# A change to a kernel

A Trainium2 kernel in raw Bass. Each change is traced through the code before it is run; then its result is given, and at the end why.

## The inputs

From the reference program:

~~~python
kernel_name = 'mk_adaln_d1_jaxref_r4_50fd78'
~~~

The reference program's inputs, by name, type and shape:

~~~text
L0_attn_x: float32 [8, 1024, 256]
L0_attn_W_q: float32 [256, 256]
L0_attn_W_k: float32 [256, 256]
L0_attn_W_v: float32 [256, 256]
L0_attn_W_o: float32 [256, 256]
L0_attn_W_down_kv: float32 [256, 64]
L0_attn_W_up_k: float32 [64, 256]
L0_attn_W_up_v: float32 [64, 256]
L0_ffn_w_gate: float32 [704, 256]
L0_ffn_w_up: float32 [704, 256]
L0_ffn_w_down: float32 [256, 704]
L0_c: float32 [8, 256]
L0_wmod: float32 [256, 1536]
~~~

## The kernel

This version passes the check below. Parts that the changes do not touch are left out, as marked.

~~~python
from contextlib import ExitStack
import concourse.bass as bass
from concourse import mybir
F32 = mybir.dt.float32
BF16 = mybir.dt.bfloat16
U32 = mybir.dt.uint32
ALU = mybir.AluOpType
ACT = mybir.ActivationFunctionType
AX = mybir.AxisListType
P = 128
B, S, D = 8, 1024, 256
H, HD, DL = 16, 16, 64
FF = 704
FP4_BLOCK = 16
EPS = 1e-5
DC = D // P
TILES = S // P
HALF = 512
UH = 4
UNITS = H // UH
TERMS = 6
KROWS = TERMS * HD
Q_TERMS = (0, 0, 1, 1, 0, 2)
K_TERMS = (0, 1, 0, 1, 2, 0)
Q_LOW, Q_UP, K_LOW, K_UP = range(4)
VW = 32
ROWS = KROWS + 3
TOEPLITZ = 2 * S - P
QUANT_STEPS = 10
MAGIC_ROOT = (2.0 ** 22 / 6.0) ** 0.5
MAGIC_BASE = 2.0 ** 24 / 3.0
IC = -(-FF // P)
# ... lines 33 to 38 stand in the diff
    st = ctx.enter_context(ExitStack())
    def sb(name, shape, dt):
        return st.enter_context(nc.sbuf_tensor(name, shape, dt))
    def sem(name):
        return st.enter_context(nc.semaphore(name))
    c_cols = sb("c_cols", [P, DC, B], F32)
    wmod_lo = sb("wmod_lo", [P, DC, 2 * D], F32)
    wk = sb("wk", [P, DC, D], F32)
    wv = sb("wv", [P, DC, D], F32)
    wkv = sb("wkv", [P, DC, D], F32)
    wkv_t = sb("wkv_t", [P, DC, D], F32)
    wd = sb("wd", [P, DC, DL], F32)
    mod_ps = st.enter_context(nc.psum_tensor("mod_ps", [P, HALF], F32))
    turn_ps = st.enter_context(nc.psum_tensor("turn_ps", [P, HALF], F32))
    down_ps = st.enter_context(nc.psum_tensor("down_ps", [P, HALF], F32))
# ... lines 54 to 76 left out
    def _(pe):
# ... lines 78 to 91 left out
        for r in range(DC):
            for k in range(DC):
                mm = pe.matmul(down_ps[:, r * DL:(r + 1) * DL], wkv_t[:, k, r * P:(r + 1) * P], wd[:, k, :],
# ... lines 95 to 97 left out
    def _(dve):
        dve.wait_ge(weights_in, 16 * 8)
        nc.vector.tensor_tensor(wkv[:], wk[:], wv[:], ALU.add).then_inc(wkv_sum, 1)
# ... lines 101 to 103 left out
        nc.vector.tensor_scalar(keep["mod_cols"][:, n:2 * n], mod_ps[:, n:2 * n], 1.0, None,
                                ALU.add).then_inc(setup_done, 1)
# ... lines 106 to 108 left out
        nc.vector.tensor_copy(keep["wkvd"][:].rearrange("p k n -> p (k n)"),
                              down_ps[:, 0:DC * DL]).then_inc(setup_done, 1)
        nc.vector.tensor_scalar(keep["wq_s"][:], keep["wq"][:], float(D) ** -0.5, None, ALU.mult).then_inc(setup_done, 1)
        dve.wait_ge(setup_done, 4)
    st.close()
def project_stage(nc, ctx, t, keep):
    st = ctx.enter_context(ExitStack())
    TH = HALF // P
    BLOCKS = 8
    RING = 8
    def sb(name, shape, dt):
        return st.enter_context(nc.sbuf_tensor(name, shape, dt))
    def sem(name):
        return st.enter_context(nc.semaphore(name))
# ... lines 123 to 131 left out
    rows = sb("rows", [P, 2, S], F32)
    full = sb("full", [P, RING, HALF], F32)
    rest = sb("rest", [P, RING, HALF], F32)
    parts = sb("parts", [P, RING, 3, HALF], BF16)
    v_out = [sb(f"v_out{i}", [P, TH, H, VW], F32) for i in range(2)]
    xt_ps = st.enter_context(nc.psum_tensor("xt_ps", [P, DC, HALF], F32))
    q_ps = st.enter_context(nc.psum_tensor("q_ps", [P, DC, HALF], F32))
    lat_ps = st.enter_context(nc.psum_tensor("lat_ps", [P, HALF], F32))
    v_ps = st.enter_context(nc.psum_tensor("v_ps", [P, HALF], F32))
    k_ps = st.enter_context(nc.psum_tensor("k_ps", [P, DC, HALF], F32))
    rows_loaded, v_preset, toeplitz_loaded = sem("rows_loaded"), sem("v_preset"), sem("toeplitz_loaded")
    x_loaded = [sem(f"x_loaded{i}") for i in range(2)]
    stats_done, aggr_done, var_ready, rstd_ready, xhat_ready = (
        sem("stats_done"), sem("aggr_done"), sem("var_ready"), sem("rstd_ready"), sem("xhat_ready"))
# ... lines 146 to 158 left out
    def _(sp):
        sp.dma_start(rows[:], t["decay_rows"]).then_inc(rows_loaded, 16)
# ... lines 161 to 199 left out
    def _(dve):
# ... lines 201 to 203 left out
        dve.wait_ge(rows_loaded, 16)
        def statistics(b, hf):
# ... lines 206 to 210 left out
            dve.wait_ge(rows_loaded, 16)
# ... lines 212 to 215 left out
            nc.vector.tensor_scalar(var_eps[:], mean_var[:, :, 1], EPS, None, ALU.add).then_inc(var_ready, 1)
        def normalise(b, hf):
            h = 2 * b + hf
            dve.wait_ge(rstd_ready, h + 1)
            for i in range(TH):
                op = nc.vector.tensor_scalar(xhat[hf][:, i, :], x_in[hf][:, i, :], mean_var[:, i, 0:1],
                                             rstd[:, i:i + 1], ALU.subtract, ALU.mult)
# ... lines 223 to 225 left out
        def splits(b, hf):
            h = 2 * b + hf
            def scaled(n):
# ... lines 229 to 231 left out
                op = nc.vector.tensor_tensor(full[:, n % RING, :], source[:, chunk, :],
                                             rows[:, version ^ tensor, hf * HALF:(hf + 1) * HALF], ALU.mult)
# ... lines 234 to 237 left out
            def without_high(n):
                dve.wait_ge(high_ready, BLOCKS * h + n + 1)
                nc.vector.tensor_tensor(rest[:, n % RING, :], full[:, n % RING, :], parts[:, n % RING, 0, :],
                                        ALU.subtract).then_inc(rest_ready, 1)
            for n in range(BLOCKS + 1):
                if n < BLOCKS:
                    scaled(n)
# ... lines 245 to 260 left out
    def _(pool):
# ... lines 262 to 265 left out
        for i in range(2):
            nc.gpsimd.memset(v_out[i][:, :, :, HD:HD + 1], 1.0).then_inc(v_preset, 1)
        pool.wait_ge(v_preset, 5)
        def inverse_std(h):
            pool.wait_ge(var_ready, h + 1)
            nc.gpsimd.tensor_tensor(rstd[:], var_eps[:], minus_half[:], ALU.pow).then_inc(rstd_ready, 1)
# ... lines 272 to 336 left out
    def _(act):
# ... lines 338 to 355 left out
        def copy_latent(b, hf):
            h = 2 * b + hf
            act.wait_ge(lat_ready, h + 1)
            nc.scalar.activation(lat_t[hf][:], lat_ps[0:DL, :], ACT.Copy).then_inc(lat_copied, 1)
        def copy_v(b, hf):
            h = 2 * b + hf
            act.wait_ge(v_free[hf], 16 * UNITS * (b + 1))
            for i, bank in enumerate((v_ps, lat_ps)):
                act.wait_ge(v_ready, 2 * h + i + 1)
                nc.scalar.activation(
                    v_out[hf][:, 2 * i:2 * i + 2, :, 0:HD],
                    bank[:].rearrange("p (t h c) -> p t h c", t=2, h=H), ACT.Copy).then_inc(v_copied, 1)
            act.wait_ge(v_copied, 2 * (h + 1))
            act.sem_inc(lat_free, 1)
        def high(b, hf, n):
# ... lines 371 to 373 left out
            nc.scalar.activation(parts[:, n % RING, 0, :], full[:, n % RING, :], ACT.Copy).then_inc(high_ready, 1)
        def middle(b, hf, n):
            act.wait_ge(rest_ready, BLOCKS * (2 * b + hf) + n + 1)
            nc.scalar.activation(parts[:, n % RING, 1, :], rest[:, n % RING, :], ACT.Copy).then_inc(middle_ready, 1)
# ... lines 378 to 395 left out
def load_stack(sp, t, dst, terms, b, u, version, loaded):
    for n, part in enumerate(terms):
        sp.dma_start(dst[n * HD:(n + 1) * HD],
                     t["splits"][b, version, part, u * UH * HD:(u + 1) * UH * HD, :].rearrange(
                         "(h d) s -> d h s", d=HD)).then_inc(loaded, 16)
def attend_stage(nc, ctx, t, w):
    st = ctx.enter_context(ExitStack())
# ... lines 403 to 411 left out
    RING = 3
# ... lines 413 to 415 left out
    def sb(name, shape, dt):
        return st.enter_context(nc.sbuf_tensor(name, shape, dt))
    def sem(name):
        return st.enter_context(nc.semaphore(name))
# ... lines 420 to 438 left out
    max_ps = st.enter_context(nc.psum_tensor("max_ps", [P, 2, S], F32))
    score_ps = st.enter_context(nc.psum_tensor("score_ps", [P, RING, HALF], F32))
    pv_ps = st.enter_context(nc.psum_tensor("pv_ps", [P, HALF], F32))
# ... lines 442 to 493 left out
    def _(sp):
# ... lines 495 to 513 left out
        def load_shift(unit, hf):
# ... lines 515 to 517 left out
            sp.dma_start(shift[:, hf], t["max_whole"].rearrange("(h c) q -> h (c q)", c=TILES)[
                :, hf * HALF:(hf + 1) * HALF].unsqueeze(0).broadcast_to([P, UH, HALF])).then_inc(shift_loaded[hf], 16)
        def store_out(unit, hf):
            b, u, n = unit // UNITS, unit % UNITS, 2 * unit + hf
            queries = slice(hf * HALF, (hf + 1) * HALF)
            sp.wait_ge(out_copied, n + 1)
            for h in range(UH):
                sp.dma_start(t["attn_t"][b, u * UH + h, :, queries],
                             out_t[h * VW:h * VW + HD, n % OUTS, :]).then_inc(out_stored[n % OUTS], 16)
            sp.dma_start(t["sums"][b, u * UH:(u + 1) * UH, queries],
                         out_t[HD:P:VW, n % OUTS, :]).then_inc(out_stored[n % OUTS], 16)
# ... lines 529 to 556 left out
        full = FF // P
        for dst, src in ((w["wdn"][:], t["w_down"].rearrange("(k p) n -> p k n", p=P)),
                         (w["wgu"][:, 0:full, :], t["w_gate"][0:full * P, :].rearrange("(k p) n -> p k n", p=P)),
                         (w["wgu"][0:LAST_I, full, :], t["w_gate"][full * P:FF, :]),
                         (w["wgu"][LAST_I:P, full, :], t["w_up"][0:P - LAST_I, :]),
                         (w["wgu"][:, full + 1:GC, :], t["w_up"][P - LAST_I:FF, :].rearrange("(k p) n -> p k n", p=P))):
# ... lines 563 to 569 left out
    def _(pool):
# ... lines 571 to 576 left out
        def decay_diagonal(unit, g):
# ... lines 578 to 581 left out
            nc.gpsimd.tensor_tensor(diag[:, g % 2], diag[:, g % 2], diag_decay[:].unsqueeze(1).broadcast_to([P, UH, P]),
                                    ALU.mult).then_inc(diag_decayed, 1)
# ... lines 584 to 606 left out
    def _(pe):
# ... lines 608 to 630 left out
        def scores(b, u, g, h):
# ... lines 632 to 638 left out
            ks = slice(kb * P, (kb + 1) * P)
# ... lines 640 to 649 left out
        def diagonals(b, u, g):
            unit, kb = UNITS * b + u, g % TILES
            ks = slice(kb * P, (kb + 1) * P)
# ... lines 653 to 705 left out
    def _(act):
        def copy_out(unit, hf):
# ... lines 708 to 711 left out
            nc.scalar.activation(out_t[:, n % OUTS, :], pv_ps[:], ACT.Copy).then_inc(out_copied, 1)
# ... lines 713 to 722 left out
        def copy_diagonal(b, u, g):
# ... lines 724 to 727 left out
            nc.scalar.activation(diag[:, g % 2].rearrange("p h n -> p (h n)"), score_ps[:, at % RING, :],
                                 ACT.Copy).then_inc(ring_drained, 1)
        def copy_turned(unit):
# ... lines 731 to 736 left out
            nc.scalar.activation(max_turned[:], bank[0:3 * UH * TILES, 0:P // 2].bitcast(BF16),
                                 ACT.Copy).then_inc(max_turn_copied, 1)
            nc.scalar.activation(max_whole[:], bank[0:UH * TILES, P:2 * P], ACT.Copy).then_inc(max_turn_copied, 1)
# ... lines 740 to 774 left out
    def _(dve):
        nc.vector.tensor_copy(ident_bf[:], w["ident"][:]).then_inc(ident_ready, 1)
        dve.wait_ge(const_loaded, 16)
        def maxima(b, u, i):
# ... lines 779 to 782 left out
            nc.vector.tensor_tensor_reduce(unread[:, i % 2, :], max_ps[:, i % 2, :], toeplitz[:, at:at + S],
                                           1.0, -3.0e38, ALU.mult, ALU.max,
                                           row_max[:, u % 2, i:i + 1]).then_inc(maxima_done, 1)
        def split_maxima(b, u, part):
            unit, whole = UNITS * b + u, row_max[:, u % 2]
            if part == 0:
                dve.wait_ge(maxima_done, MAX_TILES * (unit + 1))
                nc.vector.tensor_copy(max_parts[:, 0, :], whole).then_inc(max_parts_ready, 1)
            elif part == 1:
# ... lines 792 to 801 left out
        def decay_diagonal(b, u, g):
            dve.wait_ge(ring_drained, ring_at["diagonal", UNITS * b + u, g] + 1)
            nc.vector.tensor_tensor(diag[:, g % 2], diag[:, g % 2], diag_decay[:].unsqueeze(1).broadcast_to([P, UH, P]),
                                    ALU.mult).then_inc(late_decayed, 1)
# ... lines 806 to 851 left out
def by_block(v):
    return v.unsqueeze(2).broadcast_to([P, v.shape[-1], FP4_BLOCK])
def quantise_step(nc, step, x, buf, scale_part):
    width = x.shape[-1]
    n = width // FP4_BLOCK
    amax, scale, inverse, lowered = (scale_part[:, i, 0:n] for i in range(4))
# ... lines 858 to 860 left out
    if step == 1:
        return nc.vector.tensor_scalar(scale, amax, 1.0 / 6.0, 1e-12, ALU.mult, ALU.max)
    if step == 2:
        return nc.vector.reciprocal(inverse, scale)
    if step == 3:
        return nc.vector.tensor_scalar(lowered, inverse, 1.0 - 2.0 ** -24, None, ALU.mult)
    if step == 4:
        return nc.vector.tensor_tensor(in_blocks(unit_x), in_blocks(x), by_block(lowered), ALU.mult)
    if step == 5:
        return nc.vector.tensor_scalar(magic.bitcast(U32), unit_x.bitcast(U32), 0x7F800000, None, ALU.bitwise_and)
    if step == 6:
        return nc.vector.tensor_scalar(magic, magic, 1.0, 1.5 * 2.0 ** 22, ALU.max, ALU.mult)
    if step == 7:
        return nc.vector.tensor_tensor(unit_x, unit_x, magic, ALU.add)
    if step == 8:
        return nc.vector.tensor_tensor(unit_x, unit_x, magic, ALU.subtract)
    return nc.vector.tensor_tensor(in_blocks(x), in_blocks(unit_x), by_block(scale), ALU.mult)
def scale_step(nc, step, x, unit_x, scale_part, floor):
    n = x.shape[-1] // FP4_BLOCK
    amax, scale, inverse = (scale_part[:, i, 0:n] for i in range(3))
    if step == 0:
        return nc.vector.tensor_reduce(amax, in_blocks(x), AX.X, ALU.max, apply_absolute_value=True)
    if step == 1:
        return nc.vector.scalar_tensor_tensor(scale, amax, 1.0 / 6.0, floor[:, 0:n], ALU.mult, ALU.max)
    if step == 2:
# ... lines 886 to 891 stand in the diff
        return st.enter_context(nc.sbuf_tensor(name, shape, dt))
    def sem(name):
        return st.enter_context(nc.semaphore(name))
    wmod_hi = w["wmod_hi"]
    mod = sb("mod", [B, 4, D], F32)
    sign = sb("sign", [B, 2, D], F32)
# ... lines 898 to 929 stand in the diff
            for k in range(DC):
                mm = pe.matmul(mod_ps[0:B, j, :], w["silu_c"][:, k, :],
                               wmod_hi[:, k, 2 * j:2 * j + 2, :].rearrange("p a n -> p (a n)"),
                               start=(k == 0), stop=(k == DC - 1))
        mm.then_inc(mod_ready, 1)
        n = 0
        for i in range(IC):
            r = P if i < IC - 1 else LAST_I
            if n >= 2:
                pe.wait_ge(w_copied, n - 1)
            for k in range(DC):
                mm = pe.transpose(turn_ps[0:r, n % 2, k * P:(k + 1) * P], wdn[:, k, i * P:i * P + r], w["ident"][:])
            mm.then_inc(w_turned, 1)
            n += 1
        for k, j0 in GU_GROUPS:
            pe.wait_ge(w_copied, n - 1)
            for j in range(j0, min(j0 + 4, GC)):
                mm = pe.transpose(turn_ps[:, n % 2, (j - j0) * P:(j - j0 + 1) * P], wgu[:, j, k * P:(k + 1) * P],
# ... lines 948 to 971 stand in the diff
            act.wait_ge(w_turned, n + 1)
            nc.scalar.activation(wd_t[0:r, i, :], turn_ps[0:r, n % 2, 0:D], ACT.Copy).then_inc(w_copied, 1)
            n += 1
        for k, j0 in GU_GROUPS:
            j1 = min(j0 + 4, GC)
            act.wait_ge(w_turned, n + 1)
# ... lines 978 to 987 stand in the diff
        nc.vector.tensor_copy(mod[:, 2, :], mod_ps[0:B, 1, 0:D]).then_inc(mod_step, 1)
        dve.wait_ge(mod_step, 1)
        nc.vector.tensor_scalar(sign[:], sign[:], -1.0, None, ALU.add).then_inc(mod_step, 1)
        nc.vector.tensor_scalar(mod[:, 3, :], mod_ps[0:B, 1, D:2 * D], -1.0, -1.0, ALU.mult, ALU.add).then_inc(mod_step, 1)
        dve.wait_ge(mod_step, 4)
# ... lines 993 to 1013 stand in the diff
    N = B * TILES
    NORM_ATTENTION = 0
    PROJECT = NORM = 1
    MODULATE = 2
    ROUND_INPUT = 3
    TURN_INPUT = 4
    GATE_UP = 5
    HIDDEN = 6
    TURN_HIDDEN = 7
    DOWN = STORE = 8
    assert DOWN == STORE <= TILES
    def sb(name, shape, dt):
# ... lines 1026 to 1035 stand in the diff
    mean_var = sb("mean_var2", [P, 2], F32)
    var_eps = sb("var_eps2", [P, 1], F32)
    minus_half = sb("minus_half2", [P, 1], F32)
    rstd = sb("rstd2", [P, 1], F32)
    centred = sb("centred", [P, D], F32)
    normed = sb("normed", [P, D], F32)
    floor = sb("floor", [P, FF // FP4_BLOCK], F32)
    magic_base = sb("magic_base", [P, 1], F32)
    scaled = sb("scaled", [P, D], F32)
    h2 = [sb(f"h2_{i}", [P, D], F32) for i in range(4)]
    silu = sb("silu", [P, FF], F32)
    hid = [sb(f"hid{i}", [P, FF], F32) for i in range(2)]
    hid_t = [sb(f"hid_t{i}", [P, IC, P], F32) for i in range(2)]
    hid_buf = [[sb(f"hid_buf{i}{n}", [P, FF], F32) for n in "um"] for i in range(2)]
    hid_scale = [sb(f"hid_scale{i}", [P, 3, FF // FP4_BLOCK], F32) for i in range(2)]
    h2_buf = [[sb(f"h2_buf{i}{n}", [P, D], F32) for n in "um"] for i in range(2)]
    h2_scale = [sb(f"h2_scale{i}", [P, 3, D // FP4_BLOCK], F32) for i in range(2)]
    y_out = [sb(f"y_out{i}", [P, D], F32) for i in range(2)]
    gu_ps = st.enter_context(nc.psum_tensor("gu_ps", [P, 3 * HALF], F32))
    turn_ps = st.enter_context(nc.psum_tensor("fturn_ps", [P, HALF], F32))
# ... lines 1056 to 1062 stand in the diff
    ln_step, var_ready, rstd_ready, normed_ready, scaled_ready, h2_ready = (
        sem("ln_step"), sem("var_ready2"), sem("rstd_ready2"), sem("normed_ready"), sem("scaled_ready"), sem("h2_ready"))
    h2_step, h2_done, h2_turned, gu_ready, silu_ready = (
        sem("h2_step"), sem("h2_done"), sem("h2_turned"), sem("gu_ready"), sem("silu_ready"))
    hid_ready, hid_step, hid_rounded, hid_done = sem("hid_ready"), sem("hid_step"), sem("hid_rounded"), sem("hid_done")
    centred_ready, h2_squared, h2_magic, hid_squared, hid_magic = (
# ... lines 1069 to 1074 stand in the diff
    block = st.enter_context(nc.Block())
    def tile_at(b, i, lag):
        b, i = b + (i - lag) // TILES, (i - lag) % TILES
        return None if isinstance(b, int) and not 0 <= b < B else (b, i)
    def run(iteration):
        for i in range(TILES):
            iteration(0, i)
        for b in range(1, B):
            for i in range(TILES):
                iteration(b, i)
        for i in range(max(DOWN, STORE)):
            iteration(B, i)
    @block.sync
    def _(sp):
        def load(b, i):
            n = TILES * b + i
# ... lines 1091 to 1126 stand in the diff
            pe.wait_ge(hid_done, TILES * b + i + 1)
            pe.wait_ge(hid_copied, 2 * (TILES * b + i))
            for c in range(IC):
                rows = P if c < IC - 1 else LAST_I
                mm = pe.transpose(hid_ps[0:rows, c * P:(c + 1) * P], hid[i % 2][:, c * P:c * P + rows], w["ident"][:])
            mm.then_inc(hid_turned, 1)
        def turn_input(b, i):
            n = TILES * b + i
            pe.wait_ge(h2_done, n + 1)
            pe.wait_ge(turned_copied, n)
            for k in range(DC):
                mm = pe.transpose(turn_ps[:, k * P:(k + 1) * P], h2[i % 4][:, k * P:(k + 1) * P],
                                  w["ident"][:])
# ... lines 1140 to 1149 left out
        def iteration(b, i):
            if tile_at(b, i, PROJECT):
                project(*tile_at(b, i, PROJECT))
            if tile_at(b, i, DOWN):
                down(*tile_at(b, i, DOWN))
            if tile_at(b, i, TURN_INPUT):
                turn_input(*tile_at(b, i, TURN_INPUT))
            if tile_at(b, i, TURN_HIDDEN):
                turn_hidden(*tile_at(b, i, TURN_HIDDEN))
            if tile_at(b, i, GATE_UP):
                gate_up(*tile_at(b, i, GATE_UP))
        run(iteration)
    @block.scalar
    def _(act):
        for i in range(2):
            act.sem_inc(y_free[i], 16)
        def copy_turned(b, i):
            act.wait_ge(h2_turned, TILES * b + i + 1)
            nc.scalar.activation(turned[i % 2][:].rearrange("p k n -> p (k n)"), turn_ps[:, 0:DC * P],
                                 ACT.Copy).then_inc(turned_copied, 1)
# ... lines 1170 to 1176 left out
        def normalise(b, i):
            n = TILES * b + i
            act.wait_ge(centred_ready, n + 1)
            act.wait_ge(rstd_ready, n + 1)
            if n > 0:
                act.wait_ge(scaled_ready, n)
            nc.scalar.activation(normed[:], centred[:], ACT.Copy, scale=rstd[:]).then_inc(normed_ready, 1)
        def input_magic(b, i):
            n = TILES * b + i
            unit_x, magic = h2_buf[i % 2]
            act.wait_ge(preset, 3)
# ... lines 1188 to 1203 left out
        def copy_hidden(b, i):
            n = TILES * b + i
            act.wait_ge(hid_turned, n + 1)
            full = IC - 1
            nc.scalar.activation(hid_t[i % 2][:, 0:full, :].rearrange("p c n -> p (c n)"),
                                 hid_ps[:, 0:full * P], ACT.Copy).then_inc(hid_copied, 1)
            nc.scalar.activation(hid_t[i % 2][0:LAST_I, full, :], hid_ps[0:LAST_I, full * P:(full + 1) * P],
                                 ACT.Copy).then_inc(hid_copied, 1)
# ... lines 1212 to 1214 left out
        def iteration(b, i):
            if tile_at(b, i, MODULATE):
                normalise(*tile_at(b, i, MODULATE))
            if tile_at(b, i, TURN_INPUT):
                copy_turned(*tile_at(b, i, TURN_INPUT))
            if tile_at(b, i, ROUND_INPUT):
                input_magic(*tile_at(b, i, ROUND_INPUT))
            if tile_at(b, i, HIDDEN):
                hidden_magic(*tile_at(b, i, HIDDEN))
            if tile_at(b, i, TURN_HIDDEN):
                copy_hidden(*tile_at(b, i, TURN_HIDDEN))
            if tile_at(b, i, NORM):
                centre(*tile_at(b, i, NORM))
            if tile_at(b, i, GATE_UP):
                silu_gate(*tile_at(b, i, GATE_UP))
            if tile_at(b, i, STORE):
                store(*tile_at(b, i, STORE))
        run(iteration)
        for i in range(2):
            act.wait_ge(y_free[i], 16 * (1 + N // 2))
    @block.gpsimd
    def _(pool):
        nc.gpsimd.memset(minus_half[:], -0.5).then_inc(preset, 1)
        pool.wait_ge(preset, 1)
        nc.gpsimd.memset(floor[:], 1e-12).then_inc(preset, 1)
# ... lines 1240 to 1245 stand in the diff
            if not (isinstance(b, int) and n < 2):
                pool.wait_ge(projected, n - 1)
            pool.wait_ge(tile_loaded[i % 4], count)
            nc.gpsimd.tensor_tensor(attn[i % 2][:], attn_in[i % 4][:], inverse_in[i % 4][:],
                                    ALU.mult).then_inc(attn_ready, 1)
        def inverse_std(b, i):
            pool.wait_ge(var_ready, TILES * b + i + 1)
            nc.gpsimd.tensor_tensor(rstd[:], var_eps[:], minus_half[:], ALU.pow).then_inc(rstd_ready, 1)
        def modulate(b, i):
            n = TILES * b + i
            count, turned_count = held(pool, n + 1), held(pool, n - 3)
            pool.wait_ge(preset, 1)
# ... lines 1258 to 1267 stand in the diff
            nc.gpsimd.tensor_tensor(in_blocks(h2[i % 4][:]), in_blocks(h2_buf[i % 2][0][:]),
                                    by_block(h2_scale[i % 2][:, 1, :]), ALU.mult).then_inc(h2_done, 1)
        def hidden_product(b, i):
            n = TILES * b + i
            unit_x, magic = hid_buf[i % 2]
            pool.wait_ge(hid_step, HID_STEPS * (n + 1))
            nc.gpsimd.tensor_tensor(unit_x[:], unit_x[:], magic[:], ALU.subtract).then_inc(hid_rounded, 1)
            pool.wait_ge(hid_rounded, n + 1)
# ... lines 1276 to 1287 stand in the diff
                hidden_product(*tile_at(b, i, HIDDEN))
        run(iteration)
    @block.vector
    def _(dve):
        dve.sem_inc(down_free, 1)
        def residual(b, i):
            n = TILES * b + i
            dve.wait_ge(projected, n + 1)
            nc.vector.tensor_tensor(x1[i][:], out_ps[:, 0:D], res_in[i % 4][:], ALU.add).then_inc(x1_ready, 1)
        def statistics(b, i, step):
            n = TILES * b + i
            if step == 0:
                dve.wait_ge(x1_ready, n + 1)
                nc.vector.bn_stats(stats[:], x1[i][:]).then_inc(ln_step, 1)
            elif step == 1:
                count = held(dve, 2 * n + 1)
                dve.wait_ge(preset, 3)
                if n > 0:
                    dve.wait_ge(centred_ready, n)
                dve.wait_ge(ln_step, count)
                nc.vector.bn_aggr(mean_var[:], stats[:]).then_inc(ln_step, 1)
            else:
                dve.wait_ge(ln_step, 2 * n + 2)
                nc.vector.tensor_scalar(var_eps[:], mean_var[:, 1:2], EPS, None, ALU.add).then_inc(var_ready, 1)
        def round_input(b, i, step):
            n = TILES * b + i
            unit_x, magic = h2_buf[i % 2]
            if step == 0:
                dve.wait_ge(preset, 3)
                dve.wait_ge(h2_ready, n + 1)
                if n >= 2:
                    dve.wait_ge(h2_done, n - 1)
            else:
                dve.wait_ge(h2_step, H2_STEPS * n + step)
            if step < 4:
                op = scale_step(nc, step, h2[i % 4][:], unit_x[:], h2_scale[i % 2], floor)
            elif step == 4:
                dve.wait_ge(h2_magic, n + 1)
                op = nc.vector.tensor_tensor(unit_x[:], unit_x[:], magic[:], ALU.add)
# ... lines 1327 to 1329 left out
        def hidden(b, i):
# ... lines 1331 to 1334 left out
            nc.vector.tensor_tensor(hid[i % 2][:], gu_ps[:, FF:GU], silu[:], ALU.mult).then_inc(hid_ready, 1)
        def round_hidden(b, i, step):
            n = TILES * b + i
            unit_x, magic = hid_buf[i % 2]
            if step == 0:
                dve.wait_ge(hid_ready, n + 1)
            else:
                dve.wait_ge(hid_step, HID_STEPS * n + step)
            if step < 4:
                op = scale_step(nc, step, hid[i % 2][:], unit_x[:], hid_scale[i % 2], floor)
            else:
                dve.wait_ge(hid_magic, n + 1)
                op = nc.vector.tensor_tensor(unit_x[:], unit_x[:], magic[:], ALU.add)
            op.then_inc(hid_step, 1)
        def residual_out(b, i):
            n = TILES * b + i
# ... lines 1351 to 1356 stand in the diff
                hidden(*now_hidden)
            for step in range(4):
                if now_input:
                    round_input(*now_input, step)
                if now_hidden:
                    round_hidden(*now_hidden, step)
            if now_norm:
                residual(*now_norm)
                statistics(*now_norm, 0)
                statistics(*now_norm, 1)
            if now_input:
                round_input(*now_input, 4)
            if now_norm:
                statistics(*now_norm, 2)
            if now_input:
                round_input(*now_input, 5)
            if now_hidden:
# ... lines 1374 to 1379 stand in the diff
                 ident, decay_rows, toeplitz, diag_decay, out, stages="spaf"):
    t = {"x": x, "wq": wq, "wk": wk, "wv": wv, "wo": wo, "w_down_kv": w_down_kv, "w_up_k": w_up_k,
         "w_up_v": w_up_v, "w_gate": w_gate, "w_up": w_up, "w_down": w_down, "c": c, "wmod": wmod,
         "ident": ident, "decay_rows": decay_rows, "toeplitz": toeplitz,
         "diag_decay": diag_decay, "out": out}
    t["splits"] = nc.dram_tensor("splits", (B, 4, 3, D, S), BF16, kind="Internal").ap()
# ... lines 1386 to 1391 stand in the diff
        def sb(stack, name, shape, dt=F32):
            return stack.enter_context(nc.sbuf_tensor(name, shape, dt))
        w = {"ident": sb(ctx, "ident_sb", [P, P]), "silu_c": sb(ctx, "silu_c", [P, DC, B]),
             "wgu": sb(ctx, "wgu", [P, GC, D]), "wdn": sb(ctx, "wdn", [P, DC, FF]),
             "wmod_hi": sb(ctx, "wmod_hi", [P, DC, 4, D])}
        with ExitStack() as middle:
            w["first_low"] = [sb(middle, n + "_low0", [P, UH, S], BF16) for n in "qk"]
            w["first_low_loaded"] = middle.enter_context(nc.semaphore("low_loaded0"))
            w["toeplitz"] = sb(middle, "toeplitz_sb", [P, TOEPLITZ])
            with ExitStack() as front:
                keep = dict(w)
                for name, shape in {"wq": [P, DC, D], "wq_s": [P, DC, D], "wup_k": [DL, D], "wup_v": [DL, D],
                                    "wkvd": [P, DC, DL], "mod_cols": [P, 2 * DC * B]}.items():
                    keep[name] = sb(front, name + "_sb", shape)
                if "s" in stages:
                    setup_stage(nc, ctx, t, keep)
                if "p" in stages:
                    project_stage(nc, ctx, t, keep)
# ... lines 1410 to 1418 stand in the diff
_INS = ["L0_attn_x", "L0_attn_W_q", "L0_attn_W_k", "L0_attn_W_v", "L0_attn_W_o", "L0_attn_W_down_kv",
        "L0_attn_W_up_k", "L0_attn_W_up_v", "L0_ffn_w_gate", "L0_ffn_w_up", "L0_ffn_w_down", "L0_c", "L0_wmod"]
def constants():
    import numpy as np
    decay = float(np.float32(0.01))
    centred = np.arange(S) - S / 2.0
    rows = np.exp(decay * np.stack([-centred, centred]))
    ahead = np.arange(TOEPLITZ)[None, :] - (S - P) - np.arange(P)[:, None]
    behind = np.arange(P)[:, None] - np.arange(P)[None, :]
    return {
        "ident": np.eye(P, dtype=np.float32),
        "decay_rows": np.ascontiguousarray(np.broadcast_to(rows.astype(np.float32), (P, 2, S))),
# ... lines 1431 to 1433 left out
def kernel(**inputs):
# ... lines 1435 to 1441 left out
    for name, a in named.items():
        arrays[f"in_{name}"] = a
        args.append(nc.dram_tensor(f"in_{name}", a.shape, _mybir.dt.from_np(a.dtype), kind="ExternalInput").ap())
    out = nc.dram_tensor("out_0", (B, S, D), F32, kind="ExternalOutput").ap()
# ... lines 1446 to 1448 left out
~~~

## The check

Each version is built for the chip and then run in the instruction-level simulator with its race detector on. The run must end, and the outputs must be finite and agree with the reference within bounds. A version can fail by a data race, a semaphore race, a deadlock, NaN or inf, wrong values, a read of memory that it has not written, or a refusal by the build. The simulator fills memory that was never written with NaN and refuses most reads of bytes that still belong to an earlier tile. The race detector takes semaphore waits and drains, with what follows from them, as order. Queue order serves between TensorE's matmuls and transposes, except in the row-tile case below; on another engine it does not order a compute instruction's write after an earlier compute instruction's read, whatever the distance. It also counts as data races, when nothing orders them, two engines on one PSUM bank and 32-partition quadrant, reads included; two matmuls from different row tiles of one tiling mode into one bank and quadrant; and two Pool instructions in which different Q7 cores both read or both write the same 16 partitions, the cores being counted from each operand's start partition. A wait on an engine's compute instruction covers its earlier compute instructions. Most reads of SBUF or PSUM bytes last written under another tensor's name are refused, padding included.

## Change 1, to the kernel above

~~~diff
--- before.py
+++ after.py
@@ -33,6 +33,7 @@
 LAST_I = FF - (IC - 1) * P
 GU = 2 * FF
 GC = GU // P
+READY = 4
 def held(eng, value):
     return value if isinstance(value, int) else eng.compute_val(value)
 def setup_stage(nc, ctx, t, keep):
@@ -886,6 +887,17 @@
         return nc.vector.reciprocal(inverse, scale)
     return nc.vector.scalar_tensor_tensor(in_blocks(unit_x), in_blocks(x), 1.0 - 2.0 ** -24, by_block(inverse),
                                           ALU.mult, ALU.mult)
+def load_attention(sp, t, w, b, i):
+    sp.dma_start(w["attn_in"][i % 4][:], t["attn_t"][b, :, :, i * P:(i + 1) * P].rearrange(
+        "(k h) d s -> (h d) k s", k=DC)).then_inc(w["tile_loaded"][i % 4], 16)
+def load_inverse(sp, t, w, b, i):
+    heads = H // DC
+    for k in range(DC):
+        sp.dma_start(w["inverse_in"][i % 4][:, k, :], t["inverse"][
+            b, k * heads:(k + 1) * heads, i * P:(i + 1) * P].unsqueeze(1).broadcast_to([heads, HD, P])
+                     ).then_inc(w["tile_loaded"][i % 4], 16)
+def load_residual(sp, t, w, b, i):
+    sp.dma_start(w["res_in"][i % 4][:], t["x"][b, i * P:(i + 1) * P, :]).then_inc(w["tile_loaded"][i % 4], 16)
 def feed_setup_stage(nc, ctx, t, w):
     st = ctx.enter_context(ExitStack())
     def sb(name, shape, dt):
@@ -898,32 +910,41 @@
     size = sb("size", [B, 2, D], F32)
     select = sb("select", [B, B, P], F32)
     wgu, wdn = w["wgu"], w["wdn"]
-    wd_t = sb("wd_t", [P, IC, D], F32)
-    wo = sb("wo", [P, DC, D], F32)
+    wd_t, wo = w["wd_t"], w["wo"]
     sums = sb("sums", [P, S], F32)
     inverse = sb("inverse", [P, S], F32)
-    row_ps = st.enter_context(nc.psum_tensor("row_ps", [P, 2, 2, HALF], F32))
+    row_ps = st.enter_context(nc.psum_tensor("row_ps", [P, 2, HALF], F32))
     mod_ps = st.enter_context(nc.psum_tensor("wmod_ps", [P, 2, HALF], F32))
     turn_ps = st.enter_context(nc.psum_tensor("wturn_ps", [P, 2, HALF], F32))
     wo_loaded = sem("wo_loaded")
     select_ready, mod_ready, mod_step, rows_ready, rows_copied = (
         sem("select_ready"), sem("mod_ready"), sem("mod_step"), sem("rows_ready"), sem("rows_copied"))
-    w_turned, w_copied, gated = sem("w_turned"), sem("w_copied"), sem("gated")
+    w_turned, w_copied, gated, padded = sem("w_turned"), sem("w_copied"), sem("gated"), sem("padded")
+    mod_stored = sem("mod_stored")
     sums_loaded, sums_inverted, inverse_stored = sem("sums_loaded"), sem("sums_inverted"), sem("inverse_stored")
     block = st.enter_context(nc.Block())
-    MOD_STEPS, SCALINGS = 6, 3
+    MOD_STEPS = 6
     GU_GROUPS = [(k, j) for k in range(DC) for j in range(0, GC, 4)]
     @block.sync
     def _(sp):
         sp.dma_start(sums[:], t["sums"].rearrange("b h s -> (b h) s")).then_inc(sums_loaded, 16)
         sp.dma_start(wo[:], t["wo"].rearrange("(k p) n -> p k n", p=P)).then_inc(wo_loaded, 16)
+        for i in range(READY):
+            load_attention(sp, t, w, 0, i)
+            load_residual(sp, t, w, 0, i)
         sp.wait_ge(sums_inverted, 1)
         sp.dma_start(t["inverse"].rearrange("b h s -> (b h) s"), inverse[:]).then_inc(inverse_stored, 16)
+        sp.wait_ge(mod_step, MOD_STEPS)
+        sp.dma_start(t["mod"], mod[:]).then_inc(mod_stored, 16)
         sp.wait_ge(inverse_stored, 16)
+        for i in range(READY):
+            load_inverse(sp, t, w, 0, i)
+        sp.wait_ge(mod_stored, 16)
     @block.gpsimd
     def _(pool):
         nc.gpsimd.tensor_copy(select[:], w["ident"][0:B, 0:B].unsqueeze(2).broadcast_to([B, B, P])
                               ).then_inc(select_ready, 1)
+        nc.gpsimd.memset(wd_t[LAST_I:P, IC - 1, :], 0.0).then_inc(padded, 1)
     @block.tensor
     def _(pe):
         for j in range(2):
@@ -948,24 +969,14 @@
                                   w["ident"][:])
             mm.then_inc(w_turned, 1)
             n += 1
-        def rows(b):
-            if b >= 2:
-                pe.wait_ge(gated, SCALINGS * (b - 1))
-                pe.wait_ge(rows_copied, b - 1)
-            for j in range(2):
-                mm = pe.matmul(row_ps[:, b % 2, j, :], select[:, b, :],
-                               mod[:, 2 * j:2 * j + 2, :].rearrange("p a n -> p (a n)"), start=True, stop=True)
-            mm.then_inc(rows_ready, 1)
         pe.wait_ge(mod_step, MOD_STEPS)
         pe.wait_ge(select_ready, 1)
-        for b in range(B):
-            rows(b)
+        for j in range(2):
+            mm = pe.matmul(row_ps[:, j, :], select[:, 0, :],
+                           mod[:, 2 * j:2 * j + 2, :].rearrange("p a n -> p (a n)"), start=True, stop=True)
+        mm.then_inc(rows_ready, 1)
     @block.scalar
     def _(act):
-        def copy_rows(b):
-            act.wait_ge(rows_ready, b + 1)
-            nc.scalar.activation(w["rows"][:, b].rearrange("p a n -> p (a n)"), row_ps[:, b % 2, 1, :],
-                                 ACT.Copy).then_inc(rows_copied, 1)
         n = 0
         for i in range(IC):
             r = P if i < IC - 1 else LAST_I
@@ -978,10 +989,14 @@
             nc.scalar.activation(w["wgu_t"][:, k, j0 * P:j1 * P], turn_ps[:, n % 2, 0:(j1 - j0) * P],
                                  ACT.Copy).then_inc(w_copied, 1)
             n += 1
-        for b in range(B):
-            copy_rows(b)
+        act.wait_ge(rows_ready, 1)
+        nc.scalar.activation(w["rows"][:, 0, 2:4].rearrange("p a n -> p (a n)"), row_ps[:, 1, :],
+                             ACT.Copy).then_inc(rows_copied, 1)
+        act.wait_ge(rows_copied, 1)
     @block.vector
     def _(dve):
+        dve.wait_ge(sums_loaded, 16)
+        nc.vector.reciprocal(inverse[:], sums[:]).then_inc(sums_inverted, 1)
         dve.wait_ge(mod_ready, 1)
         gates = mod_ps[0:B, 0, :].rearrange("p (a n) -> p a n", a=2)
         nc.vector.tensor_scalar(sign[:], gates, 0.0, 2.0, ALU.is_ge, ALU.mult).then_inc(mod_step, 1)
@@ -993,21 +1008,15 @@
         nc.vector.tensor_tensor(size[:], gates, sign[:], ALU.mult).then_inc(mod_step, 1)
         dve.wait_ge(mod_step, 5)
         nc.vector.scalar_tensor_tensor(mod[:, 0:2, :], size[:], 0.25, sign[:], ALU.max, ALU.mult).then_inc(mod_step, 1)
-        dve.wait_ge(sums_loaded, 16)
-        nc.vector.reciprocal(inverse[:], sums[:]).then_inc(sums_inverted, 1)
         dve.wait_ge(wo_loaded, 16)
         dve.wait_ge(w_copied, IC)
-        full = IC - 1
-        for b in range(B):
-            dve.wait_ge(rows_ready, b + 1)
-            ga, gb = row_ps[:, b % 2, 0, 0:D], row_ps[:, b % 2, 0, D:2 * D]
-            nc.vector.tensor_tensor(w["wo_g"][:, b], wo[:], ga.unsqueeze(1).broadcast_to([P, DC, D]),
-                                    ALU.mult).then_inc(gated, 1)
-            nc.vector.tensor_tensor(w["wd_g"][:, b, 0:full], wd_t[:, 0:full, :],
-                                    gb.unsqueeze(1).broadcast_to([P, full, D]), ALU.mult).then_inc(gated, 1)
-            nc.vector.tensor_tensor(w["wd_g"][0:LAST_I, b, full], wd_t[0:LAST_I, full, :], gb[0:LAST_I],
-                                    ALU.mult).then_inc(gated, 1)
-        dve.wait_ge(gated, SCALINGS * B)
+        dve.wait_ge(padded, 1)
+        dve.wait_ge(rows_ready, 1)
+        nc.vector.tensor_tensor(w["wo_g"][:, 0], wo[:], row_ps[:, 0, 0:D].unsqueeze(1).broadcast_to([P, DC, D]),
+                                ALU.mult).then_inc(gated, 1)
+        nc.vector.tensor_tensor(w["wd_g"][:, 0], wd_t[:], row_ps[:, 0, D:2 * D].unsqueeze(1).broadcast_to([P, IC, D]),
+                                ALU.mult).then_inc(gated, 1)
+        dve.wait_ge(gated, 2)
     st.close()
 def feed_stage(nc, ctx, t, w):
     st = ctx.enter_context(ExitStack())
@@ -1026,10 +1035,8 @@
         return st.enter_context(nc.sbuf_tensor(name, shape, dt))
     def sem(name):
         return st.enter_context(nc.semaphore(name))
-    attn_in = [sb(f"attn_in{i}", [P, DC, P], F32) for i in range(4)]
-    inverse_in = [sb(f"inverse_in{i}", [P, DC, P], F32) for i in range(4)]
+    attn_in, inverse_in, res_in, tile_loaded = (w[n] for n in ("attn_in", "inverse_in", "res_in", "tile_loaded"))
     attn = [sb(f"attn{i}", [P, DC, P], F32) for i in range(2)]
-    res_in = [sb(f"res_in{i}", [P, D], F32) for i in range(4)]
     turned = [sb(f"turned{i}", [P, DC, P], F32) for i in range(2)]
     x1 = [sb(f"x1_{i}", [P, D], F32) for i in range(TILES)]
     stats = sb("stats2", [P, 6], F32)
@@ -1056,7 +1063,6 @@
     out_ps = st.enter_context(nc.psum_tensor("fout_ps", [P, HALF], F32))
     down_ps = st.enter_context(nc.psum_tensor("fdown_ps", [P, HALF], F32))
     hid_ps = st.enter_context(nc.psum_tensor("hid_ps", [P, 2 * HALF], F32))
-    tile_loaded = [sem(f"tile_loaded{i}") for i in range(4)]
     y_free = [sem(f"y_free{i}") for i in range(2)]
     preset, attn_ready, turned_copied, projected, x1_ready = (
         sem("preset"), sem("attn_ready"), sem("turned_copied"), sem("projected"), sem("x1_ready"))
@@ -1069,6 +1075,8 @@
         sem("centred_ready"), sem("h2_squared"), sem("h2_magic"), sem("hid_squared"), sem("hid_magic"))
     hid_turned, hid_copied, down_ready = sem("hid_turned"), sem("hid_copied"), sem("down_ready")
     down_free = sem("down_free")
+    rows_loaded, gated = sem("mod_rows_loaded"), sem("feed_gated")
+    GATINGS = 3
     LOADS = 4
     H2_STEPS = 6
     HID_STEPS = 5
@@ -1091,36 +1099,42 @@
             if not (isinstance(b, int) and n < 4):
                 sp.wait_ge(x1_ready, n - 3)
                 sp.wait_ge(attn_ready, n - 3)
-            tokens = slice(i * P, (i + 1) * P)
-            sp.dma_start(attn_in[i % 4][:], t["attn_t"][b, :, :, tokens].rearrange(
-                "(k h) d s -> (h d) k s", k=DC)).then_inc(tile_loaded[i % 4], 16)
-            heads = H // DC
-            for k in range(DC):
-                sp.dma_start(inverse_in[i % 4][:, k, :], t["inverse"][b, k * heads:(k + 1) * heads, tokens].unsqueeze(
-                    1).broadcast_to([heads, HD, P])).then_inc(tile_loaded[i % 4], 16)
-            sp.dma_start(res_in[i % 4][:], t["x"][b, i * P:(i + 1) * P, :]).then_inc(tile_loaded[i % 4], 16)
-        for i in range(TILES):
-            load(0, i)
-        for b in range(1, B):
+            load_attention(sp, t, w, b, i)
+            load_inverse(sp, t, w, b, i)
+            load_residual(sp, t, w, b, i)
+        def load_rows(b):
+            if b >= 2:
+                sp.wait_ge(h2_ready, TILES * (b - 1))
+                sp.wait_ge(gated, GATINGS * (b - 2))
+            sp.dma_start(w["rows"][:, b % 2], t["mod"][b].unsqueeze(0).broadcast_to([P, 4, D])).then_inc(rows_loaded, 16)
+        for b in range(B):
             for i in range(TILES):
-                load(b, i)
+                if b > 0 or i >= READY:
+                    load(b, i)
+                if i == 5 and b < B - 1:
+                    load_rows(b + 1)
     @block.tensor
     def _(pe):
         def project(b, i):
             n = TILES * b + i
             pe.wait_ge(attn_ready, n + 1)
             pe.wait_ge(x1_ready, n)
+            if b > 0 and i == 0:
+                pe.wait_ge(gated, GATINGS * (b - 1) + 1)
             for k in range(DC):
-                mm = pe.matmul(out_ps[:, 0:D], attn[i % 2][:, k, :], w["wo_g"][:, b, k, :],
+                mm = pe.matmul(out_ps[:, 0:D], attn[i % 2][:, k, :], w["wo_g"][:, b % 2, k, :],
                                start=(k == 0), stop=(k == DC - 1))
             mm.then_inc(projected, 1)
         def down(b, i):
             n = TILES * b + i
             pe.wait_ge(hid_copied, 2 * n + 2)
             pe.wait_ge(down_free, n + 1)
+            if n == 0:
+                pe.wait_ge(preset, 5)
+            if b > 0 and i == 0:
+                pe.wait_ge(gated, GATINGS * b)
             for c in range(IC):
-                rows = P if c < IC - 1 else LAST_I
-                mm = pe.matmul(down_ps[:, 0:D], hid_t[i % 2][0:rows, c, :], w["wd_g"][0:rows, b, c, :],
+                mm = pe.matmul(down_ps[:, 0:D], hid_t[i % 2][:, c, :], w["wd_g"][:, b % 2, c, :],
                                start=(c == 0), stop=(c == IC - 1))
             mm.then_inc(down_ready, 1)
         def turn_hidden(b, i):
@@ -1240,6 +1254,9 @@
         pool.wait_ge(preset, 2)
         nc.gpsimd.memset(magic_base[:], MAGIC_BASE).then_inc(preset, 1)
         pool.wait_ge(preset, 3)
+        for i in range(2):
+            nc.gpsimd.memset(hid_t[i][LAST_I:P, IC - 1, :], 0.0).then_inc(preset, 1)
+        pool.wait_ge(preset, 5)
         def normalise_attention(b, i):
             n = TILES * b + i
             count = held(pool, 16 * LOADS * ((TILES // 4) * b + i // 4 + 1))
@@ -1258,10 +1275,12 @@
             if not (isinstance(b, int) and n < 4):
                 pool.wait_ge(h2_turned, turned_count)
             pool.wait_ge(normed_ready, count)
-            nc.gpsimd.tensor_tensor(scaled[:], normed[:], w["rows"][:, b, 1, :], ALU.mult).then_inc(scaled_ready, 1)
+            if b > 0 and i == 0:
+                pool.wait_ge(rows_loaded, 16 * b)
+            nc.gpsimd.tensor_tensor(scaled[:], normed[:], w["rows"][:, b % 2, 3, :], ALU.mult).then_inc(scaled_ready, 1)
             pool.wait_ge(preset, 1)
             pool.wait_ge(scaled_ready, count)
-            nc.gpsimd.tensor_tensor(h2[i % 4][:], scaled[:], w["rows"][:, b, 0, :], ALU.add).then_inc(h2_ready, 1)
+            nc.gpsimd.tensor_tensor(h2[i % 4][:], scaled[:], w["rows"][:, b % 2, 2, :], ALU.add).then_inc(h2_ready, 1)
         def input_product(b, i):
             n = TILES * b + i
             pool.wait_ge(h2_step, H2_STEPS * (n + 1))
@@ -1276,12 +1295,12 @@
             nc.gpsimd.tensor_tensor(in_blocks(hid[i % 2][:]), in_blocks(unit_x[:]),
                                     by_block(hid_scale[i % 2][:, 1, :]), ALU.mult).then_inc(hid_done, 1)
         def iteration(b, i):
+            if tile_at(b, i, NORM_ATTENTION):
+                normalise_attention(*tile_at(b, i, NORM_ATTENTION))
             if tile_at(b, i, MODULATE):
                 modulate(*tile_at(b, i, MODULATE))
             if tile_at(b, i, NORM):
                 inverse_std(*tile_at(b, i, NORM))
-            if tile_at(b, i, NORM_ATTENTION):
-                normalise_attention(*tile_at(b, i, NORM_ATTENTION))
             if tile_at(b, i, ROUND_INPUT):
                 input_product(*tile_at(b, i, ROUND_INPUT))
             if tile_at(b, i, HIDDEN):
@@ -1351,6 +1370,22 @@
             dve.wait_ge(down_ready, n + 1)
             dve.wait_ge(y_free[i % 2], 16 * ((TILES // 2) * b + i // 2 + 1))
             nc.vector.tensor_tensor(y_out[i % 2][:], down_ps[:, 0:D], x1[i][:], ALU.add).then_inc(down_free, 1)
+        def gate_output(b):
+            dve.wait_ge(rows_loaded, 16 * b)
+            if b > 1:
+                dve.wait_ge(projected, TILES * (b - 1))
+            nc.vector.tensor_tensor(w["wo_g"][:, b % 2], w["wo"][:],
+                                    w["rows"][:, b % 2, 0, :].unsqueeze(1).broadcast_to([P, DC, D]),
+                                    ALU.mult).then_inc(gated, 1)
+        def gate_down(b, part):
+            n = IC // 2
+            chunks = slice(part * n, (part + 1) * n)
+            dve.wait_ge(rows_loaded, 16 * b)
+            if b > 1:
+                dve.wait_ge(down_ready, TILES * (b - 1))
+            nc.vector.tensor_tensor(w["wd_g"][:, b % 2, chunks], w["wd_t"][:, chunks],
+                                    w["rows"][:, b % 2, 1, :].unsqueeze(1).broadcast_to([P, n, D]),
+                                    ALU.mult).then_inc(gated, 1)
         def iteration(b, i):
             now_hidden, now_input, now_norm = (tile_at(b, i, lag) for lag in (HIDDEN, ROUND_INPUT, NORM))
             if now_hidden:
@@ -1374,6 +1409,10 @@
                 round_hidden(*now_hidden, 4)
             if tile_at(b, i, DOWN):
                 residual_out(*tile_at(b, i, DOWN))
+            if i == 7 and b < B - 1:
+                gate_output(b + 1)
+            if i in (3, 4) and 0 < b < B:
+                gate_down(b, i - 3)
         run(iteration)
     st.close()
 def block_kernel(nc, x, wq, wk, wv, wo, w_down_kv, w_up_k, w_up_v, w_gate, w_up, w_down, c, wmod,
@@ -1386,6 +1425,7 @@
     t["v"] = nc.dram_tensor("v_padded", (B, UNITS, P, TILES, UH * VW), F32, kind="Internal").ap()
     t["attn_t"] = nc.dram_tensor("attn_t", (B, H, HD, S), F32, kind="Internal").ap()
     t["sums"] = nc.dram_tensor("sums_dram", (B, H, S), F32, kind="Internal").ap()
+    t["mod"] = nc.dram_tensor("mod_rows", (B, 4, D), F32, kind="Internal").ap()
     t["inverse"] = nc.dram_tensor("inverse_dram", (B, H, S), F32, kind="Internal").ap()
     t["max_whole"] = nc.dram_tensor("max_whole_dram", (UH * TILES, P), F32, kind="Internal").ap()
     with ExitStack() as ctx:
@@ -1410,9 +1450,14 @@
             if "a" in stages:
                 attend_stage(nc, ctx, t, w)
         if "f" in stages:
-            w["rows"] = sb(ctx, "rows_sb", [P, B, 2, D])
-            w["wo_g"] = sb(ctx, "wo_g", [P, B, DC, D])
-            w["wd_g"] = sb(ctx, "wd_g", [P, B, IC, D])
+            w["rows"] = sb(ctx, "rows_sb", [P, 2, 4, D])
+            w["wo"], w["wd_t"] = sb(ctx, "wo", [P, DC, D]), sb(ctx, "wd_t", [P, IC, D])
+            w["wo_g"] = sb(ctx, "wo_g", [P, 2, DC, D])
+            w["wd_g"] = sb(ctx, "wd_g", [P, 2, IC, D])
+            w["attn_in"] = [sb(ctx, f"attn_in{i}", [P, DC, P]) for i in range(4)]
+            w["inverse_in"] = [sb(ctx, f"inverse_in{i}", [P, DC, P]) for i in range(4)]
+            w["res_in"] = [sb(ctx, f"res_in{i}", [P, D]) for i in range(4)]
+            w["tile_loaded"] = [ctx.enter_context(nc.semaphore(f"tile_loaded{i}")) for i in range(4)]
             w["wgu_t"] = sb(ctx, "wgu_t", [P, DC, GU])
             feed_setup_stage(nc, ctx, t, w)
             feed_stage(nc, ctx, t, w)
~~~

### Trace

1. Hunks in order.
 - `READY = 4`.
 - `load_attention`, `load_inverse`, `load_residual`: the old load body as helpers on `w["attn_in"]`, `w["inverse_in"]`, `w["res_in"]`, `w["tile_loaded"]`.
 - Feed setup: `wd_t`, `wo` come from `w`; `row_ps` shrinks to two banks; semaphores `padded`, `mod_stored` are new; SP preloads tiles 0..3 and stores `mod` to DRAM; Pool zeroes the tail of `wd_t`; PE, ACT and DVE handle only batch 0; the reciprocal moves first on DVE.
 - Feed: `rows_loaded`, `gated`, `load_rows`; `wo_g`, `wd_g`, `rows` become two slots; `down` uses 128 rows for every chunk; Pool zeroes the tails of `hid_t`; `normalise_attention` moves first; DVE gains `gate_output` and `gate_down`.
 - Allocation: DRAM `mod_rows`, and new shapes in `ctx`.

2. Space. The old `rows`, `wo_g`, `wd_g` took 16384 + 16384 + 49152 = 81920 bytes per partition. The new group is 8192 + 2048 + 6144 + 4096 + 12288 + 3 x 4096 = 45056, and it includes buffers that were local before. SBUF use falls. PSUM in setup falls from 8 banks to 6.

3. Preload counts. Per tile: attention 16, residual 16, inverse 2 x 16, so 64. Pool waits `16 * LOADS * (2b + i // 4 + 1)` = 64 for tiles 0..3. SP then skips tiles 0..3 in the feed (`if b > 0 or i >= READY`), and tile 4 waits `x1_ready` 1 and `attn_ready` 1 before it refills slot 0. No DMA of the second fill can count toward the first 64. The semaphore and the buffers live in `ctx`, so `st.close()` does not free them.

4. Does the early `attn_t` read precede its stores? The `attn_t` stores and the `sums` store increment the same `out_stored` semaphore in `store_out`, and setup already loaded `sums` first. The attend stage's final waits are left out. `inverse` is read only after `sp.wait_ge(inverse_stored, 16)`, and `mod` is stored after `mod_step` 6, its last DVE write. SP waits `mod_stored` 16 before the stage ends, so `mod` is not freed under the DMA.

5. Setup compute. PE writes both banks of `row_ps`, then `rows_ready`. DVE reads `row_ps[:, 0]`, ACT reads `row_ps[:, 1]`: separate banks, which the Trainium skill's PSUM page makes the unit of conflict (by quadrant). Each DVE multiply has one PSUM input, legal. ACT copies `mod[2:4]` to `rows[:, 0, 2:4]`; modulate now multiplies by index 3 and adds index 2, formerly 1 and 0, the same data. DVE's early wait for `sums_loaded` depends only on SP's first DMA, so no cycle.

6. Padding. LAST_I = 704 - 640 = 64. Pool zeroes `wd_t[64:128, 5]`, ACT fills `[0:64, 5]`; DVE waits `padded` 1 and `w_copied` 6 before reading all of `wd_t`. In the feed, `hid_t[i][64:128, 5]` is zeroed for both slots and PE waits `preset` 5 before tile 0's `down`; ACT writes only 0:64 of that chunk afterwards. The extra products are 0 x 0. Every byte has a writer under its own name.

7. Do the partial memsets mix Q7 cores? A memset from partition 64 uses cores 0..3 there, while a full one uses cores 4..7. `pool.wait_ge(preset, 3)` stands before them and `pool.wait_ge(preset, 5)` after, and the two share cores with each other. In setup the `select` copy touches only partitions 0..7. The check's rules ask for just such order. The older `preset` waits of 1 and 3 are met only by the first increments, since the new ones follow the wait for 3.

8. The `gated` order on DVE: `gate_output(1)` at (0,7) gives 1; `gate_down(1,0)` and `(1,1)` at (1,3), (1,4) give 2 and 3; `gate_output(2)` at (1,7) gives 4. PE waits `3(b-1)+1` for project: 1 for b=1, 4 for b=2, 19 for b=7. `down` waits 3b: 3, 6, 21. All match. `gate_down` uses n = 3, covering chunks 0:3 and 3:6.

9. Slot reuse. `gate_output(2)` overwrites slot 0 after `projected` 8, all of batch 0; `gate_output(7)` after 48, batches 0..5. `gate_down(2)` waits `down_ready` 8. Batch 1 uses the unused slot 1. Write after write is ordered too: `project(2,0)` waited for `gated` 4, and `gate_output(4)` waits for `projected` 24.

10. `rows` reuse. `load_rows(2)` overwrites slot 0 after `h2_ready` 8, so both Pool reads of all batch 0 tiles are finished. `load_rows(3)` overwrites slot 1 after `h2_ready` 16 and `gated` 3, so modulate, `gate_output(1)` and both `gate_down(1)` are done. `load_rows(7)` waits 48 and 15. Its source is `[4, D]` broadcast to `[P, 4, D]`, the shape of the slot.

11. Can two row loads fill one wait? Load 2 is issued at SP (1,5), after `load(1,5)` with n = 13 waited `x1_ready` 10. That increment is from DVE iteration 10, after DVE waited `rows_loaded` 16 in `gate_output(1)` at iteration 7. Thus load 1 has given its full 16 before load 2 starts, and Pool's wait for 16 at tile 8 can be met by load 1 alone. In general load b+1 needs `x1_ready` 8b+2, behind `gate_output(b)`.

12. Deadlock through the new waits? DVE at iteration 8b+7 needs load_rows(b+1), which needs `h2_ready` 8b (Pool iteration 8b+1) and `x1_ready` 8b+2: both earlier. `gate_down(b)` at 8b+3 needs `down_ready` 8(b-1), from PE iteration 8b-1. PE project of tile 8b, in iteration 8b+1, needs DVE iteration 8b-1. Nothing points forward.

13. Pool reorder. At iteration t, `normalise_attention(t)` waits `projected` t-1, that is tile t-2, in PE iteration t-1. That needs `attn_ready` t-1 (Pool t-1) and `x1_ready` t-2 (DVE t-2), which needs `h2_ready` t-4 from Pool t-3. PE iteration t-2 turns tile t-6, whose `h2_done` comes at Pool t-3. No link reaches Pool's iteration t, so moving it ahead of modulate closes no cycle. The `attn` slot of tile t-2 is free by the same wait.

14. Weighing. No fault was found. The riskiest new access is the DMA overwriting a `rows` slot read by Pool and DVE; `sp.wait_ge(h2_ready, TILES * (b - 1))` with `sp.wait_ge(gated, GATINGS * (b - 2))` closes it. The remaining doubt is the attend stage's unseen final waits for `attn_t`. The forecast is a pass.

Verdict before the run: it passes the check (chance of passing: 87 in 100).

### Result

The version failed with a data race.

~~~text
RaceCondition: Single-core race (core 0)
WRITE(var_eps2) without proper synchronization with prior op READ(var_eps2) which is Pool instruction #666, but this WRITE is only synchronized with Pool instructions through #665.
Prior Instruction I-33504 :  PL TensorTensor wait:S[var_ready2]>=1 out=[dt.float32@rstd2_set:[[1, 128], [1, 1]]] in=[dt.float32@var_eps2_set:[[1, 128], [1, 1]], dt.float32@minus_half2_set:[[1, 128], [1, 1]]] op=AluOpType.pow  update:S[rstd_ready2]++1
Current Instruction I-34673 : DVE TensorScalarPtr wait:S[ln_step]>=4 out=[dt.float32@var_eps2_set:[[1, 128], [1, 1]]] in=[dt.float32@mean_var2_set+1:[[2, 128], [1, 1]], 0.00001] op0=AluOpType.add reverse0=False op1=AluOpType.bypass reverse1=False apply_transpose=False is_tensor_scalar_addr=False is_scalar_tensor_tensor=False is_tensor_tensor_scan=False negate_second_output=False  update:S[var_ready2]++1
~~~

## Trying a fix

The current line is `statistics` step 2 of tile 1: DVE rewrites `var_eps`, waiting `ln_step` 4. The prior line is Pool's `inverse_std(0)`, #666, which reads it; DVE is synchronized only through #665, evidently `normalise_attention(1)`. Step 2 has no wait on Pool's read. Before the change, Pool iteration 1 ran `inverse_std(0)`, then `normalise_attention(1)`; its `attn_ready` reached PE, and `projected` brought that order to DVE's `residual(1)`. Moving `normalise_attention` first takes the read out of that chain. While `var_eps` stays one buffer, a repair must order each rewrite after the previous tile's read: for tile n, `rstd_ready` n, incremented by the read itself, serves. Waiting in step 2 keeps the new Pool order. `rstd` needs no such repair: `modulate` still waits `normed_ready` before `inverse_std` overwrites it.

~~~diff
--- before.py
+++ after.py
@@ -1327,4 +1327,6 @@
                 nc.vector.bn_aggr(mean_var[:], stats[:]).then_inc(ln_step, 1)
             else:
+                if n > 0:
+                    dve.wait_ge(rstd_ready, n)
                 dve.wait_ge(ln_step, 2 * n + 2)
                 nc.vector.tensor_scalar(var_eps[:], mean_var[:, 1:2], EPS, None, ALU.add).then_inc(var_ready, 1)
~~~

Tile n's write now follows the completion of `inverse_std(n - 1)`, for every tile. That Pool instruction stands in iteration n, while DVE writes in iteration n + 1; its `modulate(n - 2)` and `normalise_attention(n)` need only earlier DVE work, so no cycle should close. No space or semaphore is added. A second fault in the two-slot rows and weights, reached only at later batches, or in left-out lines remains the chief risk; a pass is likely. Chance of passing: 83 in 100.

The patched version passed the check.

The run confirms that holding the rewrite of `var_eps` behind `rstd_ready` ends the race, and the check found no second fault behind it; the patched version was not run on a chip. It is a cure, and the new Pool order stays. DVE gives up only running ahead of Pool's `pow`. Putting `normalise_attention` back after `inverse_std` should also serve, at the price of that hunk, but was not tried.

## Why change 1 failed

By the check's rules a wait on an engine's compute instruction covers its earlier compute instructions, never a later one. `attn_ready` therefore protected the read of `var_eps` only while it was raised after that read in Pool's order.

The architecture page of the Trainium skill calls engines independent and unsynced access a real hazard. On a chip tile 1's variance could replace tile 0's before Pool reads it, if Pool is late enough; how often is not run.

The trace in hindsight. Step 13 is where the trace failed. It tested the reorder only for a cycle ("No link reaches Pool's iteration t, so moving it ahead of modulate closes no cycle") and for the `attn` slot. It did not ask which buffers relied on `attn_ready` standing after `inverse_std` in Pool's order, and it names only the move past modulate.

`var_eps` is one `[P, 1]` buffer with no slots, written by DVE every tile and read by Pool. That its writer had no direct wait on that read was visible before the run.

Step 13 also places `attn_ready` t-1 at "Pool t-1"; it is raised for tile t-2 at Pool iteration t-2, which leaves the no-cycle conclusion standing. Step 14's "No fault was found" and its choice of the `rows` slot as riskiest fall with step 13.

To carry over. When an instruction that raises a semaphore is moved earlier on its engine, list the reads and writes that it now precedes, and for each check whether a conflicting later access on another engine was ordered after it only through that semaphore.
